# A change to a kernel

A Trainium2 kernel in raw Bass. Each change is traced through the code before it is run; then its result is given, and at the end why.

## The inputs

The reference program's inputs, by name, type and shape:

~~~text
L0_attn_x: float32 [2, 1024, 128]
L0_attn_Wq: float32 [128, 128]
L0_attn_Wk: float32 [128, 128]
L0_attn_Wv: float32 [128, 128]
L0_attn_Wo: float32 [128, 128]
L0_attn_Wd: float32 [1, 128]
L0_attn_bd: float32 [1]
L0_attn_out_scale: float32 [1]
L0_ffn_routers: float32 [4, 128, 16]
L0_ffn_W1: float32 [16, 128, 512]
L0_ffn_W2: float32 [16, 512, 128]
L1_attn_W_ctrl: float32 [128, 864]
L1_attn_b_ctrl: float32 [864]
L1_attn_W_block: float32 [64, 2, 2]
L1_attn_qconv_w: float32 [128, 4]
L1_attn_kconv_w: float32 [128, 4]
L1_attn_vconv_w: float32 [128, 4]
L1_attn_rms_m_w: float32 [8]
L1_attn_rms_v_w: float32 [128]
L1_attn_W_out: float32 [256, 128]
L1_attn_b_out: float32 [128]
L1_ffn_router_w: float32 [8, 128]
L1_ffn_router_b: float32 [8]
L1_ffn_expert_w: float32 [8, 128, 128]
L1_ffn_expert_b: float32 [8, 128]
~~~

## The kernel

This version passes the check below. Parts that the changes do not touch are left out, as marked.

~~~python
import math
import concourse.bass as bass
from concourse import mybir
from contextlib import ExitStack
F32 = mybir.dt.float32
BF16 = mybir.dt.bfloat16
I32 = mybir.dt.int32
ALU = mybir.AluOpType
ACT = mybir.ActivationFunctionType
AX_X = mybir.AxisListType.X
def build(nc, ins, out):
    x_in = ins["L0_attn_x"]
    B, S, D = x_in.shape
    P = 128
    N = B * S
    NT = N // P
    TB = S // P
    routers, W1, W2 = ins["L0_ffn_routers"], ins["L0_ffn_W1"], ins["L0_ffn_W2"]
    L, _, E = routers.shape
    FF = W1.shape[2]
    FC = FF // P
    NS = NT + E - 1
    SCALE = float(D) ** -0.5
    G = 4
    NG = NT // G
    R = 4
    PRE = R + (NS - R) % R
    XW = D + 2
    E1 = ins["L1_ffn_expert_w"].shape[0]
    HD = ins["L1_attn_rms_m_w"].shape[0]
    H = D // HD
    K = ins["L1_attn_qconv_w"].shape[1]
    NCTRL = ins["L1_attn_W_ctrl"].shape[1]
    sizes = [D, D // 2, D, D, D, D, H, H, D]
    OFF = [sum(sizes[:n]) for n in range(len(sizes) + 1)]
    HS = 2
    HP = H // HS
    DP = D // HS
    CH = P // HS
    C = N // CH
    NC = S // C
    CB = 512 // C
    SB = 512 // DP
    XN = 2 * HD * HP * HD
    QR = 4
    JP = P // DP
    CG = 4
    NCG = NC // CG
    VL = 16
    VC = S // VL
    VP = VC // 2
# ... lines 52 to 60 stand in the diff
    READS_AT = NC // 2 + LAG + 1
    LEN_AT, TURN_AT, PROJ_AT = READS_AT + 2, READS_AT + 5, READS_AT + 7
    ROUTE_AT = 1
    HALVES_AT = {4: (0, 1), 6: (2, 3), 7: (4, 5), 8: (6, 7), 15: (14, 15), 20: (20, 21),
                 **{t: (t - 1,) for t in range(9, 15)}, **{t: (t,) for t in range(16, 20)}, **{t: (t + 1,) for t in range(21, C - 1)}}
    EXPERTS_AT = {6: 1, 7: 2, 8: 3, 9: 4, 10: 5, 12: 6, 14: 7, 15: 8, 17: 9, 19: 10, **{2 * t - 2: t for t in range(11, NT)}}
    SUMS_AT = {5: 0, 7: 1, 8: 2, 9: 3, 11: 4, 13: 5, 15: 6, 16: 7, 18: 8, 20: 9, **{2 * t + 1: t for t in range(10, NT - 2)},
# ... lines 68 to 74 stand in the diff
    assert B * NC * HS == P and B * (D // 2) == P and OFF[-1] == NCTRL
    assert VPROJ + 2 * NG < NC and PROJ_AT + 1 < NC
    assert D == P and (NS - PRE) % R == 0 and PRE > R
    xs_dram = [nc.dram_tensor(f"sorted_x{l}", [NS * P, XW], F32, kind="Internal") for l in range(L)]
    y_dram = nc.dram_tensor("results", [N + NS * P, D], F32, kind="Internal")
    with ExitStack() as ctx:
        def sb(name, shape, dt=F32):
            return ctx.enter_context(nc.sbuf_tensor(name, shape, dt))
        def sem(name):
            return ctx.enter_context(nc.semaphore(name))
        PS = ctx.enter_context(nc.psum_tensor("PS", [P, 8, 512], F32))
        W1s = sb("W1s", [P, E * FF])
        W2s = sb("W2s", [P, E * FC * D])
        xres = sb("xres", [P, NT, D])
        xrow = sb("xrow", [P, NT, XW])
        xcur = xrow[:, :, 0:D]
        xT = sb("xT", [P, N])
        slotbuf = sb("slotbuf", [P, 4 * S])
        blank = slotbuf[:, 0:NS * XW].rearrange("p (t d) -> p t d", d=XW)
        qT = sb("qT", [P, N])
        kT = sb("kT", [P, N])
        vtok = sb("vtok", [P, NT, D])
        wdec = sb("wdec", [P, 2, S])
        swt = sb("swt", [P, 2, S])
        retT = sb("retT", [P, S])
        ident = sb("ident", [P, P])
        ltri = sb("ltri", [P, P], BF16)
        ones_bf = sb("ones_bf", [P, P], BF16)
        dist_i = retT[:, :].bitcast(I32)
        dist = sb("dist", [P, S])
        after = sb("after", [P, P])
        row_i = sb("row_i", [P, NS], I32)
        rev_i = sb("rev_i", [P, E], I32)
        rev = sb("rev", [P, E])
        tix_i = sb("tix_i", [P, NS], I32)
        tix = sb("tix", [P, NS])
        one_e = sb("one_e", [P, E])
        rw = sb("rw", [P, L, E])
        rw0 = sb("rw0", [P, E + 1])
        wraw = sb("wraw", [P, 4, D])
# ... lines 115 to 145 left out
        w2st = swt[:, 1, 0:2 * FF].rearrange("p (b f) -> p b f", b=2)
        selbuf = sb("selbuf", [P, NT * 32])
        wc = sb("wc", [P, NCTRL])
        ew_raw = sb("ew_raw", [P, E1, D])
        ewT = sb("ewT", [P, E1 * D])
        ebias = ew_raw[:, 0:G, :]
        rw1 = sb("rw1", [P, E1])
        rb1 = sb("rb1", [P, E1])
        taps = sb("taps", [P, 3, K])
        cosb = sb("cosb", [P, S])
        plane_tmp = sb("plane_tmp", [P, S])
        cbias = sb("cbias", [P, 3])
        pbias = sb("pbias", [P, 5])
        abbias = sb("abbias", [P, 2 * HP])
        ogbias = sb("ogbias", [P, D])
        obias = sb("obias", [P, D])
        wblk = sb("wblk", [P, 4])
        nwblk = sb("nwblk", [P, 4])
        wmrow = sb("wmrow", [1, HD])
        wmrow16 = sb("wmrow16", [1, HS, HD, HP])
        wmcol = sb("wmcol", [P, 1])
        wvcol = sb("wvcol", [P, 1])
        wo_m = sb("wo_m", [P, D])
        wo_v = sb("wo_v", [P, D])
        headsel = sb("headsel", [P, H])
        headmean = sb("headmean", [P, H])
        headof = sb("headof", [P, H])
        headin = sb("headin", [P, HP])
        perm = sb("perm", [P, P])
        seqmean = sb("seqmean", [P, B])
        eps_col = sb("eps_col", [P, 1])
        eps_kq = sb("eps_kq", [P, 1])
        ones_row = sb("ones_row", [1, P])
        abraw = sb("abraw", [P, C, 2 * HP])
        ab = sb("ab", [P, C, 2 * HP])
        nstd = wraw[:, :, :].rearrange("p n d -> p (n d)").rearrange("p (n m) -> p n m", n=2)
        pred = ex[:, :, :].rearrange("p t e -> p (t e)")[:, 0:2 * HD * HP].rearrange("p (c h) -> p c h", h=HP)
        scratch = plane_tmp[:, :]
        vprod = wT[:, :, :].rearrange("p n d -> p (n d)")[:, 0:8 * VC].rearrange("p (r i q c) -> p r i q c", r=2, i=2, q=2)
        yprod = scratch[:, 0:4 * VC].rearrange("p (r i c) -> p r i c", r=2, i=2)
# ... lines 186 to 192 stand in the diff
        lg1 = tcmpbuf[:, :].rearrange("p (n t e) -> p n t e", n=4, e=E1)
        sel = selbuf[:, :].rearrange("p (t e) -> p t e", t=NT)
        rev1 = rev[:, E - E1:E]
        U = 2 * S
        u = [W1s[:, n * U:(n + 1) * U] for n in range(4)] + [W2s[:, n * U:(n + 1) * U] for n in range(4)]
        pre = W1s[:, 0:3 * B * (K - 1 + S)].rearrange("p (n b t) -> p n b t", n=3, b=B)
        post = [u[4], u[5], u[6]]
        squares_of = (u[7], vtok[:, :, :].rearrange("p t d -> p (t d)"))
        u0p, u1p = swt[:, 0, :], swt[:, 1, :]
        angp, kp, cosp = retT[:, :], dist[:, :], cosb[:, :]
        sinp = kp
        cos_part = (plane_tmp[:, :], angp, W1s[:, 7 * S:8 * S], cosp)
        mpl = slotbuf[:, :].rearrange("p (r i t) -> p r i t", r=2, i=2)
        zneg = hbuf[:, :].rearrange("p (r t) -> p r t", r=2)
        Mt = mpl.rearrange("p r i (t c) -> p r i t c", t=VL)
        Zt = zneg.rearrange("p r (t c) -> p r t c", t=VL)
        Kc = qT[:, :].rearrange("p (t h i) -> p t h i", t=C, h=HP)
        Qc = kT[:, :].rearrange("p (t h i) -> p t h i", t=C, h=HP)
        Vc = vtok[:, :, :].rearrange("p t d -> p (t d)").rearrange("p (t h i) -> p t h i", t=C, h=HP)
        bKc = wdec[:, :, :].rearrange("p b (t h i) -> p (b t) h i", h=HP, i=HD)
        xcur_f = xrow[:, :, :].rearrange("p t d -> p (t d)")[:, 0:XN]
        X = [v.rearrange("p (c h i) -> p c h i", h=HP, i=HD) for v in (xcur_f, u[0][:, 0:XN])]
        tmp = u[1][:, 0:XN].rearrange("p (c h i) -> p c h i", h=HP, i=HD)
        aX = u[2][:, 0:XN].rearrange("p (c h i) -> p c h i", h=HP, i=HD)
        qX = [v.rearrange("p (c h i) -> p c h i", h=HP, i=HD)
              for v in (u[3][:, 0:XN], u[3][:, XN:2 * XN], u[1][:, XN:2 * XN], u[2][:, XN:2 * XN])]
        qeffT = u[4].rearrange("p (t c) -> p t c", t=C)
        olocT = swt[:, :, :].rearrange("p b (t c) -> p (b t) c", c=CH)
        PT = qT[:, 0:HD * CH].rearrange("p (i c) -> p i c", i=HD)
        QT = qT[:, HD * CH:2 * HD * CH].rearrange("p (j c) -> p j c", j=HD)
        QT0 = u[2][:, 0:HD * CH].rearrange("p (q m c) -> p q m c", q=HS, c=CH)
        Sall = kT[:, 0:HD * CH].rearrange("p (c j) -> p c j", j=HD)
        BD = u[3][:, U // 2:U // 2 + 2 * B * CG * DP].rearrange("p (n b c m) -> p n b c m", n=2, b=B, c=CG)
        BDS = u[3][:, 0:2 * B * CG * DP].rearrange("p (n b c m) -> p n b c m", n=2, b=B, c=CG)
        gate = u[5].rearrange("p (t d) -> p t d", d=D)
        vproj = u[6].rearrange("p (t d) -> p t d", d=D)
        vT = u[7].rearrange("p (b t) -> p b t", b=B)
        vsq = slotbuf[:, 0:U].rearrange("p (r t) -> p r t", r=2)
        vstd, vinv = mx[:, :].rearrange("p (b t) -> p b t", b=B), first
# ... lines 232 to 341 left out
        vec_done = sem("vec_done")
# ... lines 343 to 454 left out
        def _(pool):
            seq = [0]
            def step(ins_):
                seq[0] += 1
                ins_.then_inc(pool_seq, 1)
                pool.wait_ge(pool_seq, seq[0])
# ... lines 461 to 510 left out
            for l in range(L):
                pool.wait_ge(xs_cleared[l], 16)
                pool.wait_ge(pos_ready, l + 1)
                for t in range(NT):
                    pool.indirect_dma_start(xs_dram[l][:, :], bass.IndirectOffsetOnAxis(ap=pos[:, t:t + 1], axis=0),
                                            xrow[:, t, :], None).then_inc(scattered, 16)
                def put(i, c):
                    k = i * R + c
                    r = c % R
                    ids, results = (k * 2 + 2 * (l * NS + 1), k + (l * NS + 1))
                    if not isinstance(k, int):
                        ids, results = pool.to_reg(ids), pool.to_reg(results)
                    pool.wait_ge(xs_cleared[l], 16)
                    pool.wait_ge(id_ready, ids)
                    pool.wait_ge(y_ev, results)
                    pool.indirect_dma_start(y_dram[:, :], bass.IndirectOffsetOnAxis(ap=slot_id[:, r:r + 1], axis=0),
                                            yring[:, r, :], None).then_inc(y_put[r], 16)
                for k in range(PRE):
                    put(0, k)
                with pool.Fori(0, (NS - PRE) // R) as i:
                    for n in range(R):
                        put(i, PRE + n)
            step(pool.memset(ebias, 0.0))
            step(pool.memset(pre[:, 0, :, 0:K - 1], 0.0))
            step(pool.memset(pre[:, 1, :, 0:K - 1], 0.0))
            pool.memset(pre[:, 2, :, 0:K - 1], 0.0).then_inc(pads, 1)
            pool.wait_ge(xt_tr, NG * (L + 1))
            step(pool.memset(xcur_f, 0.0))
            pool.affine_select(out=X[0], in_=X[0], compare_op=ALU.not_equal, fill=1.0, base=0,
                               pattern=[[1, 2 * HD], [0, HP], [-1, HD]], channel_multiplier=0).then_inc(xstate0, 1)
            def vec_join(m, z, m0, z0, m_out, z_out, n, op):
                for r in range(2):
                    seq[0] += 1
                    pool.tensor_tensor(vprod[:, r, :, :, 0:n], m[:, r, :, :].unsqueeze(2).to_broadcast([P, 2, 2, n]),
                                       m0, ALU.mult).then_inc(pool_seq, 1)
                step(pool.tensor_tensor(yprod[:, :, :, 0:n], m, z0.unsqueeze(1).to_broadcast([P, 2, 2, n]), ALU.mult))
                seq[0] += 1
                pool.tensor_tensor(m_out, vprod[:, :, 0, :, 0:n], vprod[:, :, 1, :, 0:n], ALU.add).then_inc(pool_seq, 1)
                step(pool.tensor_tensor(ysum[:, :, 0:n], yprod[:, :, 0, 0:n], yprod[:, :, 1, 0:n], ALU.add))
                return pool.tensor_tensor(z_out, ysum[:, :, 0:n], z, op)
# ... lines 551 to 556 stand in the diff
                step(pool.tensor_tensor(sq[:, :, 0:4], sq[:, :, 0:4], sq[:, :, 4:8], ALU.add))
                step(pool.tensor_tensor(sq[:, :, 0:2], sq[:, :, 0:2], sq[:, :, 2:4], ALU.add))
                pool.tensor_tensor(nstd[:, n, :], sq[:, :, 0], sq[:, :, 1], ALU.add).then_inc(len2_ready, 1)
            pool.wait_ge(sincos, 2)
            step(pool.tensor_tensor(cosp, cosp, cosp, ALU.mult))
            pool.tensor_scalar(cosp, cosp, -2.0, 1.0, ALU.mult, ALU.add).then_inc(cos_ready, 1)
            squared_lengths(0)
            squared_lengths(1)
            for n in range(4):
                if n == BK_AT:
                    pool.wait_ge(unit_ready, 1)
                    pool.wait_ge(ab_ready, 1)
                    pool.tensor_tensor(bKc, Kc, ab[:, :, HP:2 * HP].unsqueeze(3).to_broadcast([P, C, HP, HD]),
                                       ALU.mult).then_inc(bk_ready, 1)
                r, i = n % 2, n // 2
                pool.wait_ge(prod_ready, n + 1)
                pool.wait_ge(pa_ev, U_EV)
                step(pool.tensor_tensor(mpl[:, r, i, :], mpl[:, r, i, :], (u0p, u1p)[r], ALU.mult))
            pool.wait_ge(pa_ev, C_EV)
            pool.wait_ge(unit_ready, 2)
            for t in range(C):
                pool.wait_ge(x_new, 2 * (t + 1))
                if t >= QR:
                    pool.wait_ge(rT_mm, t - QR + 1)
                pool.tensor_tensor(qX[t % QR], X[(t + 1) % 2], Qc[:, t, :, :].unsqueeze(1).to_broadcast([P, 2 * HD, HP, HD]),
                                   ALU.mult).then_inc(r_ready, 1)
                if t < 4:
                    r = t // 2
                    if t % 2 == 0:
                        step(pool.tensor_scalar(swt[:, r, :], swt[:, r, :], 1.0, None, ALU.subtract))
                    else:
                        pool.tensor_tensor(zneg[:, r, :], zneg[:, r, :], swt[:, r, :], ALU.mult).then_inc(planes_ready, 1)
                        pool.wait_ge(planes_ready, r + 1)
                    if t == 3:
                        step(pool.tensor_scalar(Zt[:, :, 0, :], Zt[:, :, 0, :], -1.0, None, ALU.mult))
                elif t < 4 + VSTEPS:
                    for v in range(1 + (t - 4) * (VL - 1) // VSTEPS, 1 + (t - 3) * (VL - 1) // VSTEPS):
                        vec_step(v)
                elif t == 4 + VSTEPS:
# ... lines 596 to 606 stand in the diff
                pool.wait_ge(ysum_ev, NG)
                pool.wait_ge(gate_ev, NG)
                step(pool.tensor_tensor(vproj[:, tt, :], vproj[:, tt, :], obias[:, :].unsqueeze(1).to_broadcast([P, G, D]), ALU.add))
                step(pool.tensor_tensor(vproj[:, tt, :], vproj[:, tt, :], gate[:, tt, :], ALU.mult))
                pool.tensor_tensor(xres[:, tt, :], xres[:, tt, :], vproj[:, tt, :], ALU.add).then_inc(xg_ready, 1)
            for g in range(NCG - 1):
                if g >= 2:
                    pool.wait_ge(corr_mm, B * CG * (g - 1))
                for b in range(B):
                    pool.wait_ge(s_ready[b], CG * (g + 1) - 1)
                    c0 = b * NC + g * CG
                    pool.tensor_tensor(BDS[:, g % 2, b, :, :].rearrange("p c (j h) -> p (c j) h", h=HP),
                                       Sall[:, c0:c0 + CG, :].rearrange("p c j -> p (c j)").unsqueeze(2).to_broadcast([P, CG * HD, HP]),
                                       headin[:, :].unsqueeze(1).to_broadcast([P, CG * HD, HP]),
                                       ALU.mult).then_inc(bds_ready, 1)
            for n in range(NG):
                result_base(n)
        @block.vector
        def _(dve):
            seq = [0]
            def step(ins_):
                seq[0] += 1
                ins_.then_inc(dve_seq, 1)
                dve.wait_ge(dve_seq, seq[0])
            def mark(ins_):
                seq[0] += 1
                ins_.then_inc(dve_seq, 1)
                return seq[0]
            def norm_mean(n, g):
                tt = slice(g * G, (g + 1) * G)
                if n == 0:
                    dve.wait_ge(ld_x[g], 16)
                else:
                    dve.wait_ge(ld_tok[g], 16 * L)
                    dve.wait_ge(attn_added, B * (TB // G))
                    step(dve.tensor_tensor(xres[:, tt, :], xres[:, tt, :], xcur[:, tt, :], ALU.add))
                step(dve.tensor_reduce(stat[:, 0, tt], xres[:, tt, :], AX_X, ALU.add))
                step(dve.tensor_scalar(stat[:, 0, tt], stat[:, 0, tt], 1.0 / D, None, ALU.mult))
                dve.tensor_tensor(xcur[:, tt, :], xres[:, tt, :], stat[:, 0, tt].unsqueeze(2).to_broadcast([P, G, D]),
                                  ALU.subtract).then_inc(centred, 1)
# ... lines 647 to 652 left out
            def norm_scale(n, g):
# ... lines 654 to 656 left out
                dve.tensor_tensor(xcur[:, tt, :], xcur[:, tt, :], stat[:, 1, tt].unsqueeze(2).to_broadcast([P, G, D]),
# ... lines 658 to 670 left out
            def route(l):
# ... lines 672 to 677 left out
                dve.tensor_tensor(sh[:, :, :], lg[:, :, 0:E], mx[:, :].unsqueeze(2).to_broadcast([P, NT, E]),
                                  ALU.subtract).then_inc(shifted, 1)
                dve.wait_ge(shifted, l + 1)
                step(dve.scalar_tensor_tensor(out=rt[:, :, :], in0=sh[:, :, :], scalar=0.0,
                                              in1=rev[:, :].unsqueeze(1).to_broadcast([P, NT, E]),
                                              op0=ALU.is_ge, op1=ALU.mult))
                step(dve.tensor_reduce(first[:, :], rt[:, :, :], AX_X, ALU.max))
                first_b = first[:, :].unsqueeze(2).to_broadcast([P, NT, E])
# ... lines 686 to 696 left out
                step(dve.scalar_tensor_tensor(out=rt[:, :, :],
                                              in0=ecnt[:, 2, :].unsqueeze(1).to_broadcast([P, NT, E]), scalar=float(P),
# ... lines 699 to 703 left out
                step(dve.tensor_tensor(tcmp[:, :, :], ecnt[:, 1, :].unsqueeze(1).to_broadcast([P, NS, E]),
                                       tix[:, :].unsqueeze(2).to_broadcast([P, NS, E]), ALU.is_le))
# ... lines 706 to 733 left out
            def prepare():
# ... lines 735 to 739 left out
                for q in range(HS):
                    dve.tensor_copy(wmrow16[:, q, :, :], wmrow[:, :].unsqueeze(2).to_broadcast([1, HD, HP])).then_inc(diag_ready, 1)
# ... lines 742 to 767 left out
            for l in range(L):
# ... lines 769 to 777 left out
                elif l == B:
# ... lines 779 to 815 left out
            def unit(n, dst):
# ... lines 817 to 819 left out
                dve.tensor_tensor(v, v, nstd[:, n, :].unsqueeze(2).to_broadcast([P, C * HP, HD]), ALU.mult).then_inc(unit_ready, 1)
# ... lines 821 to 829 left out
            dve.tensor_tensor(abraw[:, :, :], bank().rearrange("p (t h) -> p t h", t=C),
                              abbias[:, :].unsqueeze(1).to_broadcast([P, C, 2 * HP]), ALU.add).then_inc(pd_ev, 1)
# ... lines 832 to 845 left out
            SUM_AT = [(C // NT * G) * (g + 1) + 4 for g in range(NG - 1)]
# ... lines 847 to 851 left out
            def route2():
                dve.tensor_tensor(lg1[:, 0, :, :], bank()[:, 0:NT * E1].rearrange("p (t e) -> p t e", t=NT),
                              rb1[:, :].unsqueeze(1).to_broadcast([P, NT, E1]), ALU.add).then_inc(pd_ev, 1)
                dve.wait_ge(pd_ev, job[0])
                step(dve.tensor_reduce(mx[:, :], lg1[:, 0, :, :], AX_X, ALU.max))
                dve.tensor_tensor(lg1[:, 1, :, :], lg1[:, 0, :, :], mx[:, :].unsqueeze(2).to_broadcast([P, NT, E1]),
                                  ALU.subtract).then_inc(sh1, 1)
                dve.wait_ge(sh1, 1)
            def choose2():
                step(dve.scalar_tensor_tensor(out=lg1[:, 3, :, :], in0=lg1[:, 1, :, :], scalar=0.0,
                                              in1=rev1.unsqueeze(1).to_broadcast([P, NT, E1]),
                                              op0=ALU.is_ge, op1=ALU.mult))
                step(dve.tensor_reduce(first[:, :], lg1[:, 3, :, :], AX_X, ALU.max))
                step(dve.tensor_tensor(lg1[:, 0, :, :], lg1[:, 3, :, :], first[:, :].unsqueeze(2).to_broadcast([P, NT, E1]),
# ... lines 866 to 869 left out
                dve.tensor_tensor(sel[:, :, 0:E1], lg1[:, 0, :, :], wprob[:, :].unsqueeze(2).to_broadcast([P, NT, E1]),
# ... lines 871 to 873 left out
            for t in range(C):
                x, xn = X[t % 2], X[(t + 1) % 2]
                v = Vc[:, t, :, :].rearrange("p h j -> p j h")
                key = Kc[:, t, :, :].unsqueeze(1).to_broadcast([P, HD, HP, HD])
                bkey = bKc[:, t, :, :].unsqueeze(1).to_broadcast([P, HD, HP, HD])
                if t == 0:
                    pred_t = mark(dve.tensor_copy(pred[:, T_, :], Kc[:, 0, :, :].rearrange("p h i -> p i h")))
                    pred_r = mark(dve.tensor_scalar(pred[:, R_, :], v, -1.0, None, ALU.mult))
                    dve.wait_ge(dve_seq, pred_t)
                    outer_t = mark(dve.tensor_tensor(tmp[:, T_, :, :], pred[:, T_, :].unsqueeze(3).to_broadcast([P, HD, HP, HD]),
                                                     bkey, ALU.mult))
                else:
                    dve.wait_ge(x_new, 2 * t)
                    prod_r = mark(dve.tensor_tensor(tmp[:, R_, :, :], x[:, R_, :, :], key, ALU.mult))
                    dve.wait_ge(dve_seq, prod_t)
                    pred_t = mark(dve.tensor_reduce(pred[:, T_, :], tmp[:, T_, :, :], AX_X, ALU.add))
                    dve.wait_ge(dve_seq, prod_r)
                    sum_r = mark(dve.tensor_reduce(pred[:, R_, :], tmp[:, R_, :, :], AX_X, ALU.add))
                    dve.wait_ge(dve_seq, pred_t)
                    outer_t = mark(dve.tensor_tensor(tmp[:, T_, :, :], pred[:, T_, :].unsqueeze(3).to_broadcast([P, HD, HP, HD]),
                                                     bkey, ALU.mult))
                    dve.wait_ge(dve_seq, sum_r)
                    pred_r = mark(dve.tensor_tensor(pred[:, R_, :], pred[:, R_, :], v, ALU.subtract))
                if t == ROUTE_AT:
                    route2()
                elif t == ROUTE_AT + 2:
                    choose2()
                elif t in SUM_AT:
                    expert_sum(SUM_AT.index(t))
                dve.wait_ge(dve_seq, outer_t)
                dve.wait_ge(ax_ready, t + 1)
                if t >= 2:
                    dve.wait_ge(r_ready, t - 1)
                dve.tensor_tensor(xn[:, T_, :, :], aX[:, T_, :, :], tmp[:, T_, :, :], ALU.subtract).then_inc(x_new, 1)
                dve.wait_ge(dve_seq, pred_r)
                outer_r = mark(dve.tensor_tensor(tmp[:, R_, :, :], pred[:, R_, :].unsqueeze(3).to_broadcast([P, HD, HP, HD]),
                                                 bkey, ALU.mult))
                if t < C - 1:
                    dve.wait_ge(x_new, 2 * t + 1)
                    prod_t = mark(dve.tensor_tensor(tmp[:, T_, :, :], xn[:, T_, :, :],
# ... lines 914 to 940 stand in the diff
                elif i == 0:
                    step(dve.tensor_tensor(Zt[:, r, :, :], Zt[:, r, :, :], t4, ALU.add))
                else:
                    for b in range(B):
                        rows = slice(b * P // B, (b + 1) * P // B)
# ... lines 946 to 953 stand in the diff
                                  PT[:, :, b * NC:b * NC + CG].rearrange("p i c -> p c i").unsqueeze(3).to_broadcast([P, CG, HD, HP]),
                                  headin[:, :].unsqueeze(1).unsqueeze(1).to_broadcast([P, CG, HD, HP]),
                                  ALU.mult).then_inc(bd_first, 1)
            dve.wait_ge(trans_ev, 6)
            dve.wait_ge(s0_ready, 1)
            for b in range(B):
                dve.tensor_copy(Sall[:, b * NC + 1, :], QT[:, :, b * NC]).then_inc(s_ready[b], 1)
            def reads(n):
                half = ORDER[n]
                dve.wait_ge(corr_mm, B * (NC // 2 if half % 2 == 0 else NC))
                src = PS[:, half, :].rearrange("p (c t) -> p c t", t=C)
                cc = slice(half * (CH // NG), (half + 1) * (CH // NG))
                dve.tensor_tensor(oT[:, half * 512:(half + 1) * 512].rearrange("p (c t) -> p c t", t=C), src,
                                  olocT[:, :, cc].rearrange("p t c -> p c t"), ALU.add).then_inc(o_ready, 1)
            def lengths(n):
                half = ORDER[n]
                dve.wait_ge(ostd_ready, n + 1)
                dve.reciprocal(oinv[:, half * G * H:(half + 1) * G * H],
                               ostd[:, half * G * H:(half + 1) * G * H]).then_inc(oinv_ready, 1)
            def normed(n):
                half = ORDER[n]
                dve.wait_ge(o_ready, n + 1)
                dve.wait_ge(oinv_tr, n + 1)
                cols = slice(half * 512, (half + 1) * 512)
                dve.scalar_tensor_tensor(out=mT[:, cols], in0=oT[:, cols], scalar=wmcol[:, 0:1], in1=PS[:, half, :],
                                         op0=ALU.mult, op1=ALU.mult).then_inc(m_ready, 1)
            def result(n):
                half = ORDER[n]
                tt = slice(half * G, (half + 1) * G)
                dve.wait_ge(out_mm, n + 1)
                dve.wait_ge(xg_ready, n + 1)
                step(dve.tensor_tensor(xcur[:, tt, :], PS[:, half, :].rearrange("p (t d) -> p t d", t=G), gate[:, tt, :], ALU.mult))
                dve.tensor_tensor(xres[:, tt, :], xres[:, tt, :], xcur[:, tt, :], ALU.add).then_inc(x3_ready, 1)
            for c in range(1, NC - 1):
                for b in range(B):
# ... lines 989 to 1001 stand in the diff
                elif c == VADD:
                    dve.wait_ge(vsq_ready, 2 * B)
                    dve.tensor_tensor(vsq[:, 0, :], vsq[:, 0, :], vsq[:, 1, :], ALU.add).then_inc(vadd_ready, 1)
                elif c == VINV:
                    dve.wait_ge(vstd_ready, 1)
                    dve.reciprocal(vinv[:, :], mx[:, :]).then_inc(vinv_ready, 1)
                for n in range(2):
                    if c == READS_AT + n:
                        reads(n)
                    elif c == LEN_AT + n:
                        lengths(n)
                    elif c == TURN_AT + n:
                        normed(n)
            g = NCG - 1
            dve.wait_ge(corr_mm, B * CG * (g - 1))
            for b in range(B):
                dve.wait_ge(s_ready[b], NC - 1)
                c0 = b * NC + g * CG
                dve.tensor_tensor(BDS[:, g % 2, b, :, :].rearrange("p c (j h) -> p (c j) h", h=HP),
                                  Sall[:, c0:c0 + CG, :].rearrange("p c j -> p (c j)").unsqueeze(2).to_broadcast([P, CG * HD, HP]),
                                  headin[:, :].unsqueeze(1).to_broadcast([P, CG * HD, HP]),
                                  ALU.mult).then_inc(bds_last, 1)
            reads(2)
            reads(3)
            result(0)
            result(1)
            lengths(2)
            lengths(3)
            normed(2)
            normed(3)
            result(2)
            result(3)
        @block.scalar
        def _(act):
            def norm_squares(n, g):
                act.wait_ge(centred, n * NG + g + 1)
                act.activation(xT[:, g * 512:(g + 1) * 512].rearrange("p (t d) -> p t d", t=G),
                               xcur[:, g * G:(g + 1) * G, :], ACT.Square).then_inc(squared, 1)
            def norm_roots(n, g):
# ... lines 1041 to 1116 left out
            def plane(n, dst, func):
                by_chunk = dst.rearrange("p (t c) -> p c t", t=VL)
                for h in range(S // 512):
                    act.activation(by_chunk[:, h * 512 // VL:(h + 1) * 512 // VL, :], bank().rearrange("p (c t) -> p c t", t=VL),
# ... lines 1121 to 1204 left out
            for t in range(C):
# ... lines 1206 to 1234 left out
            act.wait_ge(trans_ev, 6)
            PTb = PT.rearrange("p i (b c) -> p b c i", b=B)
            def vec_proj(half):
                act.wait_ge(vp_mm, half + 1)
                act.wait_ge(vinv_ready, 1)
                g = ORDER[half]
                for t in range(g * G, (g + 1) * G):
                    o = act.activation(vproj[:, t, :], PS[:, 6 + half % 2, t % G * D:(t % G + 1) * D],
                                       ACT.Copy, scale=vinv[:, t:t + 1])
                o.then_inc(vp_ev, 1)
            def squares(n):
                half = ORDER[n]
                act.wait_ge(o_ready, n + 1)
                act.activation(osq[:, half * 512:(half + 1) * 512], oT[:, half * 512:(half + 1) * 512],
                               ACT.Square).then_inc(osq_ready, 1)
            def roots(n):
                half = ORDER[n]
                act.wait_ge(oms_mm, n + 1)
                act.activation(ostd[:, half * G * H:(half + 1) * G * H], PS[:, half, 0:G * H], ACT.Sqrt,
                               bias=eps_col[:, 0:1]).then_inc(ostd_ready, 1)
            def spread(n):
                half = ORDER[n]
                act.wait_ge(oinv_ready, n + 1)
                act.activation(oinvx[:, half * 512:(half + 1) * 512].rearrange("p (n j h) -> p n j h", j=HD, h=HP),
                               oinv[:, half * G * H:(half + 1) * G * H].rearrange("p (n h) -> p n h", h=HP)
                               .unsqueeze(2).to_broadcast([P, G * HS, HD, HP]), ACT.Copy).then_inc(oinvx_ready, 1)
            def blocks(g):
                if g >= 2:
                    for b in range(B):
                        act.wait_ge(scan_mm[b], CG * (g - 1) - 1)
                for h in range(HP):
                    o = act.activation(BD[:, g % 2, :, :, h::HP], PTb[:, :, g * CG:(g + 1) * CG, :],
                                       ACT.Copy, scale=headin[:, h:h + 1])
                o.then_inc(bd_ready, 1)
            def vec_square(r):
                for b in range(B):
                    act.wait_ge(v_ready, B * r + b + 1)
                    act.activation(vsq[b * P // B:(b + 1) * P // B, r, :], vT[r * P // 2:(r + 1) * P // 2, b, :],
                                   ACT.Square).then_inc(vsq_ready, 1)
            blocks(1)
            reads_evac(C // G - 1)
            blocks(2)
            blocks(3)
            vec_square(0)
            blocks(4)
            vec_square(1)
            blocks(5)
            act.wait_ge(vms_mm, 1)
            act.activation(vstd[:, :], PS[:, 6, 0:NT].rearrange("p (t b) -> p b t", b=B), ACT.Sqrt,
                           bias=eps_col[:, 0:1]).then_inc(vstd_ready, 1)
            blocks(6)
            vec_proj(0)
            squares(0)
            blocks(7)
            squares(1)
            vec_proj(1)
            roots(0)
            spread(0)
            roots(1)
            vec_proj(2)
            spread(1)
            vec_proj(3)
            for n in range(2, NG):
                squares(n)
            for n in range(2, NG):
                roots(n)
                spread(n)
        @block.tensor
        def _(pe):
            def tokens_T(l, g):
                if l % L == 0:
                    pe.wait_ge(layer_x, l // L * NG + g + 1)
                else:
                    pe.wait_ge(ld_tok[g], 16 * l)
                if g >= 2:
                    pe.wait_ge(xt_ready, l * NG + g - 1)
                for t in range(G):
                    m = pe.transpose(PS[:, g % 2, t * P:(t + 1) * P], xcur[:, g * G + t, :], ident[:, :])
                m.then_inc(xt_tr, 1)
            def logits(l):
                ne = E + 1 if l == 0 else E
                rhs = rw0[:, :] if l == 0 else rw[:, l, :]
                for t in range(NT):
                    if t % G == 0:
                        pe.wait_ge(xt_ready, l * NG + t // G + 1)
                    m = pe.matmul(PS[:, 2, t * ne:(t + 1) * ne], xT[:, t * P:(t + 1) * P], rhs, start=True, stop=True)
                m.then_inc(logits_mm, 1)
            def ranks(l):
                pe.wait_ge(hot_ready, l + 1)
                pe.matmul(PS[:, 3, 0:NT * E], ltri[:, :], hot[:, :, :].rearrange("p t e -> p (t e)"),
                          start=True, stop=False)
                for t in range(NT - 1):
                    later = PS[:, 3, (t + 1) * E:NT * E].rearrange("p (t e) -> p t e", e=E)
                    pe.matmul(later, ones_bf[:, :], hot[:, t:t + 1, :].to_broadcast([P, NT - 1 - t, E]),
                              start=False, stop=(t == NT - 2))
                for t in range(NT):
                    m = pe.matmul(PS[:, 4, 0:E], ones_bf[:, :], hot[:, t, :], start=(t == 0), stop=(t == NT - 1))
                m.then_inc(rank_mm, 1)
            def qkv():
                pe.wait_ge(w_ready, 1)
                for n in range(3 * NG):
                    if n >= 3:
                        pe.wait_ge(qkv_ready, n - 2)
                    bank = PS[:, 5 + n % 3, :]
                    g = n % NG
# ... lines 1340 to 1419 left out
            for l in range(L):
# ... lines 1421 to 1434 left out
                elif l == B:
# ... lines 1436 to 1456 left out
            def plane(first_col, stride):
                for h in range(S // 512):
                    o = abank()
                    for b in range(B):
                        m = pe.matmul(o[b * 64:(b + 1) * 64, :], wc[:, first_col:first_col + 63 * stride + 1:stride],
# ... lines 1462 to 1466 left out
            def by_step(v, t):
                return v.rearrange("p (c t) -> p t c", t=C)[:, t, :]
# ... lines 1469 to 1492 left out
            for t in range(C):
# ... lines 1494 to 1530 left out
            def transitions():
                pe.wait_ge(x_new, 2 * C)
                x = X[C % 2]
# ... lines 1534 to 1538 left out
                pe.wait_ge(rT_ev, C // G - 1)
# ... lines 1540 to 1562 left out
            for t in range(C):
# ... lines 1564 to 1584 left out
                if 1 <= t < C - 1:
                    reads(t - 1)
            transitions()
            def correct(b, c):
                g = c // CG
                if c == 0 and b == 0:
                    pe.wait_ge(rT_ev, C // G)
# ... lines 1592 to 1597 left out
                for q in range(HS):
                    m = pe.matmul(PS[part_rows(q), ch // CB, (ch % CB) * C:(ch % CB + 1) * C], BDS[part_rows(q), g % 2, b, c % CG, :],
# ... lines 1600 to 1608 left out
            def vec_proj(n, tiles):
                if n == 0:
                    pe.wait_ge(vstd_ready, 1)
                if n >= 2:
                    pe.wait_ge(vp_ev, n - 1)
                b = n % 2
                for t in tiles:
                    tb = ORDER[n] % 2 * G + t
                    m = pe.matmul(PS[:, 6 + b, t * D:(t + 1) * D], vT[:, b, tb * P:(tb + 1) * P], wo_v[:, :],
                                  start=True, stop=True)
                if t == G - 1:
                    m.then_inc(vp_mm, 1)
# ... lines 1621 to 1643 left out
            for c in range(1, NC - 1):
                if c == 1:
                    pe.wait_ge(bd_first, B)
                elif c % CG == 0:
# ... lines 1648 to 1656 left out
                if c <= 2:
                    reads(C - 3 + c)
                if VSUM <= c < VSUM + 2:
                    vec_squares(range((c - VSUM) * TB // 2, (c - VSUM + 1) * TB // 2))
                if VPROJ <= c < VPROJ + 2 * NG:
                    n, k = (c - VPROJ) // 2, (c - VPROJ) % 2
                    vec_proj(n, range(k * G // 2, (k + 1) * G // 2))
                for n in range(2):
                    if c == READS_AT + 1 + n:
                        mean_squares(n)
                    elif c == TURN_AT - 1 + n:
                        turn(n)
                    elif c == PROJ_AT + n - 1:
# ... lines 1670 to 1704 left out
~~~

## The check

Each version is built for the chip and then run in the instruction-level simulator with its race detector on. The run must end, and the outputs must be finite and agree with the reference within bounds. A version can fail by a data race, a semaphore race, a deadlock, NaN or inf, wrong values, a read of memory that it has not written, or a refusal by the build. The simulator fills memory that was never written with NaN and refuses most reads of bytes that still belong to an earlier tile.

## Change 1, to the kernel above

~~~diff
--- before.py
+++ after.py
@@ -52,9 +52,7 @@
     ORDER = (0, 2, 1, 3)
     LAG = 5
     VQ = VP // 2
-    VEARLY, VPER = 4, 3
-    VFILL = 1 + -(-(VQ - 1 - VEARLY) // VPER)
-    VFINAL = VFILL + 2
+    VFINAL = 2
     VADD = VFINAL + 9
     VSUM, VINV = VADD + 1, VADD + 4
     VPROJ = VINV + 1
@@ -68,7 +66,8 @@
                2 * NT - 2: NT - 2, 2 * NT - 1: NT - 1}
     SELT_AT = 4
     BK_AT = 2
-    VSTEPS = C - 8
+    VSTEPS = C - 12
+    VPER = 3
     U_EV = 5 * NG + 3 * 2
     V_EV = U_EV + NG
     C_EV = V_EV + 2 * 2
@@ -186,7 +185,6 @@
         ysum = scratch[:, 4 * VC:6 * VC].rearrange("p (r c) -> p r c", r=2)
         mpair = scratch[:, 6 * VC:6 * VC + 4 * VP].rearrange("p (r i c) -> p r i c", r=2, i=2)
         zpair = scratch[:, 8 * VC:8 * VC + 2 * VP].rearrange("p (r c) -> p r c", r=2)
-        yfill = scratch[:, 9 * VC:9 * VC + 2 * VP].rearrange("p (r c) -> p r c", r=2)
         mquad = scratch[:, 10 * VC:10 * VC + 4 * VQ].rearrange("p (r i c) -> p r i c", r=2, i=2)
         zquad = scratch[:, 11 * VC:11 * VC + 2 * VQ].rearrange("p (r c) -> p r c", r=2)
         y0 = sb("y0", [P, 2, VC])
@@ -551,6 +549,20 @@
             def vec_step(t):
                 step(vec_join(Mt[:, :, :, t, :], Zt[:, :, t, :], Mt[:, :, :, t - 1, :], Zt[:, :, t - 1, :],
                               Mt[:, :, :, t, :], Zt[:, :, t, :], VC, ALU.subtract))
+            def vec_start(k):
+                a, c = 4 * k, 4 * k + 4
+                step(pool.tensor_tensor(yprod[:, :, :, 0], mquad[:, :, :, k], y0[:, :, a].unsqueeze(1).to_broadcast([P, 2, 2]),
+                                        ALU.mult))
+                step(pool.tensor_tensor(ysum[:, :, 0], yprod[:, :, 0, 0], yprod[:, :, 1, 0], ALU.add))
+                step(pool.tensor_tensor(y0[:, :, c], ysum[:, :, 0], zquad[:, :, k], ALU.add))
+            def vec_fill(stride):
+                if stride == 4:
+                    n, m, z = VQ, mpair[:, :, :, 0::2], zpair[:, :, 0::2]
+                else:
+                    n, m, z = VP, Mt[:, :, :, VL - 1, 0::2], Zt[:, :, VL - 1, 0::2]
+                step(pool.tensor_tensor(yprod[:, :, :, 0:n], m, y0[:, :, 0::stride].unsqueeze(1).to_broadcast([P, 2, 2, n]), ALU.mult))
+                step(pool.tensor_tensor(ysum[:, :, 0:n], yprod[:, :, 0, 0:n], yprod[:, :, 1, 0:n], ALU.add))
+                return pool.tensor_tensor(y0[:, :, stride // 2::stride], ysum[:, :, 0:n], z, ALU.add)
             def squared_lengths(n):
                 pool.wait_ge(sq_ready, NG * (n + 1))
                 sq = squares_of[n].rearrange("p (m i) -> p m i", i=HD)
@@ -596,11 +608,17 @@
                     m, z = Mt[:, :, :, VL - 1, :], Zt[:, :, VL - 1, :]
                     step(vec_join(m[:, :, :, 1::2], z[:, :, 1::2], m[:, :, :, 0::2], z[:, :, 0::2], mpair, zpair, VP, ALU.add))
                 elif t == 5 + VSTEPS:
-                    vec_join(mpair[:, :, :, 1::2], zpair[:, :, 1::2], mpair[:, :, :, 0::2], zpair[:, :, 0::2], mquad, zquad, VQ,
-                             ALU.add).then_inc(vec_done, 1)
+                    step(vec_join(mpair[:, :, :, 1::2], zpair[:, :, 1::2], mpair[:, :, :, 0::2], zpair[:, :, 0::2], mquad, zquad, VQ,
+                                  ALU.add))
+                    step(pool.memset(y0[:, :, 0], 0.0))
+                elif t > 5 + VSTEPS:
+                    for k in range(VPER * (t - 6 - VSTEPS), min(VPER * (t - 5 - VSTEPS), VQ - 1)):
+                        vec_start(k)
             pool.wait_ge(r_ready, C)
             step(pool.memset(Sall[:, 0:1, :], 0.0))
             pool.memset(Sall[:, NC:NC + 1, :], 0.0).then_inc(s0_ready, 1)
+            step(vec_fill(4))
+            vec_fill(2).then_inc(vec_done, 1)
             def result_base(n):
                 tt = slice(ORDER[n] * G, (ORDER[n] + 1) * G)
                 pool.wait_ge(vp_ev, n + 1)
@@ -914,27 +932,10 @@
                                                     Kc[:, t + 1, :, :].unsqueeze(1).to_broadcast([P, HD, HP, HD]), ALU.mult))
                 dve.wait_ge(dve_seq, outer_r)
                 dve.tensor_tensor(xn[:, R_, :, :], aX[:, R_, :, :], tmp[:, R_, :, :], ALU.subtract).then_inc(x_new, 1)
-            def vec_start(k):
-                if k == 0:
-                    step(dve.memset(y0[:, :, 0], 0.0))
-                    dve.wait_ge(vec_done, 1)
-                a, c = 4 * k, 4 * k + 4
-                step(dve.scalar_tensor_tensor(out=y0[:, :, c], in0=mquad[:, :, 0, k], scalar=y0[:, 0, a:a + 1],
-                                              in1=zquad[:, :, k], op0=ALU.mult, op1=ALU.add))
-                step(dve.scalar_tensor_tensor(out=y0[:, :, c], in0=mquad[:, :, 1, k], scalar=y0[:, 1, a:a + 1],
-                                              in1=y0[:, :, c], op0=ALU.mult, op1=ALU.add))
-            def vec_fill(stride):
-                if stride == 4:
-                    n, m, z = VQ, mpair[:, :, :, 0::2], zpair[:, :, 0::2]
-                else:
-                    n, m, z = VP, Mt[:, :, :, VL - 1, 0::2], Zt[:, :, VL - 1, 0::2]
-                to = y0[:, :, stride // 2::stride]
-                for i in range(2):
-                    step(dve.tensor_tensor(yfill[:, :, 0:n], m[:, :, i, :],
-                                           y0[:, i, 0::stride].unsqueeze(1).to_broadcast([P, 2, n]), ALU.mult))
-                    step(dve.tensor_tensor(to, yfill[:, :, 0:n], z if i == 0 else to, ALU.add))
             def vec_final(n):
                 r, i = n // 4, n // 2 % 2
+                if n == 0:
+                    dve.wait_ge(vec_done, 1)
                 t4 = sinp.rearrange("p (t c) -> p t c", t=VL)
                 if n % 2 == 0:
                     step(dve.tensor_tensor(t4, Mt[:, r, i, :, :], y0[:, i, :].unsqueeze(1).to_broadcast([P, VL, VC]), ALU.mult))
@@ -946,8 +947,6 @@
                         dve.tensor_tensor(vT[r * P // 2:(r + 1) * P // 2, b, :].rearrange("p (c t) -> p t c", t=VL),
                                           Zt[rows, r, :, :], t4[rows, :, :], ALU.add).then_inc(v_ready, 1)
                     dve.wait_ge(v_ready, B * (r + 1))
-            for k in range(VEARLY):
-                vec_start(k)
             dve.wait_ge(trans_ev, 5)
             for b in range(B):
                 dve.tensor_tensor(BD[:, 0, b, :, :].rearrange("p c (i h) -> p c i h", h=HP),
@@ -989,13 +988,7 @@
                     dve.wait_ge(scan_mm[b], c)
                     dve.tensor_tensor(Sall[:, b * NC + c + 1, :], PS[:, 4 + b, 0:HD], QT[:, :, b * NC + c],
                                       ALU.add).then_inc(s_ready[b], 1)
-                for k in range(VEARLY + VPER * (c - 1), VEARLY + VPER * c):
-                    if k < VQ - 1:
-                        vec_start(k)
-                if c == VFILL:
-                    vec_fill(4)
-                    vec_fill(2)
-                elif c == VFILL + 1:
+                if c == 1:
                     expert_sum(NG - 1)
                 elif VFINAL <= c < VFINAL + 8:
                     vec_final(c - VFINAL)
~~~

### Trace

1. The diff, hunk by hunk.
 - Constants: `VEARLY`, the old `VPER` and `VFILL` go, and `VFINAL = 2`. `VADD`, `VSUM`, `VINV`, `VPROJ` move with it.
 - `VSTEPS = C - 12`, `VPER = 3`: the Pool step schedule changes.
 - `yfill` view (scratch at 9*VC) is removed.
 - New Pool `vec_start` and `vec_fill`: `yprod`, `ysum`, `y0`, `mquad`, `zquad`, `mpair`, `zpair`, `Mt`, `Zt`.
 - Pool t loop: the quad join becomes a `step`, then `y0` memset and starts. After the `Sall` memsets come both fills, and `vec_done` moves to the last.
 - Vector: `vec_start` and `vec_fill` are removed, and `vec_final(0)` waits `vec_done`.
 - The early starts are dropped before `trans_ev` 5.
 - Chunk loop: starts and fills are dropped, and `expert_sum(NG - 1)` runs at c == 1.

2. Sizes. `B * (D // 2) == P` with D = 128 gives B = 2. `B * NC * HS == P` gives NC = 32. `ORDER` and `result(0..3)` give NG = 4, so NT = 16, N = 2048, S = 1024, C = 32. Then VC = 64, VP = 32, VQ = 16, CG = 4, NCG = 8. Before: VFILL = 5, VFINAL = 7, VADD = 16, VSUM = 17, VINV = 20, VPROJ = 21. After: VFINAL = 2, VADD = 11, VSUM = 12, VINV = 15, VPROJ = 16. READS_AT stays 16 + 5 + 1 = 22. The asserts hold: 16 + 8 = 24 < 32.

3. Pool schedule. VSTEPS = 20: t = 4 gives range(1, 1), t = 23 gives v = 15, so v covers 1..15. The pair join is at t = 24 and the quad join at 25. Starts: t = 26 does k = 0..2, t = 30 does 12..14, t = 31 does none. Fifteen starts write y0 at 4..60, all that `0::4` needs beside the zeroed column 0. No index is missing.

4. Are the new operands legal and right? `y0[:, :, a].unsqueeze(1)` broadcast to [P, 2, 2] runs over r with i last, matching `mquad[:, :, :, k]`; the sum takes i = 0 and i = 1, then `zquad`. The fills use [P, 2, 2, 16] and [P, 2, 2, 32] within `yprod`'s VC width of 64. Everything lies in SBUF, which the Trainium skill requires of GpSimd since it cannot reach PSUM. Shapes close.

5. Can a Pool read see stale bytes? In `vec_start` and `vec_fill` each product, sum and add, except the add of `vec_fill(2)`, is wrapped in `step`, which waits on `pool_seq`. The quad join's own z is now stepped too. `vec_fill(2).then_inc(vec_done, 1)` is last, and `vec_final(0)` has `dve.wait_ge(vec_done, 1)`. This orders `y0`, `Mt`, `Zt` for the Vector engine. The removed waits took only removed reads with them.

6. Is `slotbuf` safe as `vsq`? `vsq[:, 0]` covers mpl r = 0, i = 0, which ScalarE writes after `v_ready`, raised once the r = 0 reads are over. `vsq[:, 1]` covers r = 0, i = 1, written after `v_ready` 3 and 4. The fill's `Mt` reads precede `vec_done`. Closed by those counts.

7. `expert_sum(3)` at c == 1: its body is left out. The printed `SUMS_AT` puts the last tensor sum at t = 31, before `transitions()`, so the tensor work comes earlier in that queue. Nothing printed goes against the move.

8. Does the earlier Vector schedule block against ScalarE? At c = 11 Vector waits `vsq_ready` 4. ScalarE's `vec_square(1)` sits behind `blocks(4)`, which waits `scan_mm[b]` >= 4 * 3 - 1 = 11. Vector's own c = 11 addition has already waited for 11, so this passes exactly at the limit. At c = 15 Vector waits `vstd_ready`; ScalarE's square root sits behind `blocks(5)`, needing 15, and behind `vms_mm`, produced at c = 13. That also passes.

9. Does TensorE's earlier `vec_proj` block? Tensor runs n = (c - 16) // 2: n = 0 at c = 16, 17; n = 1 at 18, 19; n = 2 at 20, 21; n = 3 at 22, 23. The wait is `if n >= 2: pe.wait_ge(vp_ev, n - 1)`. At c = 20 it needs vp_ev 1. ScalarE's order is `blocks(6)`, `vec_proj(0)`. `blocks(6)` needs scan_mm 19, reached at c = 19, so vp_ev becomes 1 and c = 20, 21 go through.

10. At c = 22, n = 3 needs vp_ev 2, raised by ScalarE's `vec_proj(1)`. The lines ahead of that are `squares(0)`, `blocks(7)`, `squares(1)`. `blocks(7)` has `act.wait_ge(scan_mm[b], CG * (g - 1) - 1)` = 4 * 6 - 1 = 23. Can scan_mm reach 23 while TensorE stands in iteration 22? The scan lines themselves are left out, but Vector's `dve.wait_ge(scan_mm[b], c)` and the reuse wait in `blocks` (slot g - 2 ends at chunk 4(g - 1) - 1) both fix one increment per b and c. The loop's `c % CG == 0` test places chunk c's scan in iteration c. The 23rd comes in iteration 23, behind the blocked wait.

11. Is another route open? `squares(1)` also needs o_ready 2, from `reads(1)` at Vector's c = READS_AT + 1 = 23, after `scan_mm` 23; that is blocked as well. ScalarE's queue is strict FIFO by the Trainium skill's TensorE page, and its waits sit in program order, so `vec_proj(1)` cannot pass `blocks(7)`. TensorE's reordering there concerns weight loads only, so the scan of c = 23 cannot overtake. In the old code n = 3 fell at c = 27, after scan 23 and `reads(1)`, which explains why the same lines ran.

12. Weighing: the Pool arithmetic, ordering and buffer reuse hold. The moved VPROJ closes a cycle on every schedule: TensorE at c = 22 waits vp_ev 2, ScalarE waits scan_mm 23 in `blocks(7)`, and that scan stands behind TensorE's wait. The forecast is a deadlock.

Verdict before the run: it deadlocks (chance of passing: 3 in 100).

### Result

The version deadlocked.

~~~text
DeadlockException: Deadlock detected!
simulate(): machine quiescent with 52 timeline(s) still parked — deadlock:
  core 0 I-1724: parked on SemWait { wait: SyncWait { sync_type: semaphore, id: 210, ant_name: Some("corr_mm"), wait_mode: sem_ge_imm, wait_value: Some(40), wait_reg: None }, receive_overhead_ns: 8 }
  core 0 I-4309: parked on SemWait { wait: SyncWait { sync_type: semaphore, id: 205, ant_name: Some("scan_mm0"), wait_mode: sem_ge_imm, wait_value: Some(23), wait_reg: None }, receive_overhead_ns: 7 }
  core 0 I-485: parked on SemWait { wait: SyncWait { sync_type: semaphore, id: 239, ant_name: Some("x3_ready"), wait_mode: sem_ge_imm, wait_value: Some(1), wait_reg: None }, receive_overhead_ns: 0 }
[cut]
~~~

## Trying a fix

Steps 10 and 11 found it: `scan_mm0` at 23 fits `blocks(7)` and Vector's c = 23; `corr_mm` at 40 fits Pool's g = 6, `x3_ready` a later consumer; the rest is cut. The third `vp_ev` wait must follow iteration 23, so `VPROJ` has to be at least 18.

~~~diff
--- before.py
+++ after.py
@@ -56,5 +56,5 @@
     VADD = VFINAL + 9
     VSUM, VINV = VADD + 1, VADD + 4
-    VPROJ = VINV + 1
+    VPROJ = VINV + 3
     READS_AT = NC // 2 + LAG + 1
     LEN_AT, TURN_AT, PROJ_AT = READS_AT + 2, READS_AT + 5, READS_AT + 7
~~~

Projection 2 now starts at c = 22 and needs `vp_ev` 1, available after scan 19 and the first projection at c = 19. Projection 3 starts at c = 24, after scan 23 lets `blocks(7)` and `reads(1)` pass; projection 1 ended at c = 21. The assert gives 26 < 32, and `turn` at 26 and 27 follows all projections. The remaining risk is a left-out wait or a later buffer hazard that the deadlock hid; neither looks likely. Chance of passing: 86 in 100.

The patched version passed the check.

The pass confirms that delaying the projections by two trips breaks the cycle; it was not run on a chip. The patch cures it and gives up two of the five trips by which the projections had moved, keeping the earlier `VSUM` and `VINV`. "`VPROJ` has to be at least 18" is not shown: 17 would put the wait in iteration 23, and whether scan 23 is issued ahead of it rests on left-out lines.

## Why change 1 failed

The deciding rule is that a wait in an in-order queue may not depend on work queued behind it, directly or through another engine's queue. It comes from the printed waits and the Trainium skill's strict FIFO for ScalarE. The old `VPROJ` of 21 kept these lines apart, five trips later, with ScalarE's order the same. A chip would hang on the same semaphores (not run).

The trace in hindsight. The forecast was right, and by the real cause. Steps 10 and 11 decided it, and they hold.

Step 10 inferred the placement of the scan, whose own lines are left out, from the printed waits around it; the deadlock and the pass with a later `VPROJ` agree with it. Step 7 rested on the unseen body of `expert_sum`. The patched version differs from the failing one only in `VPROJ`, so the Pool code of steps 3 to 6 and the move in step 7 passed the check with it, though no run tested them alone.

To carry over. When a stage constant moves one engine's work to earlier loop trips, recompute for each moved wait the trip in which it falls, and check that the engine which answers it has nothing queued ahead that needs work which the waiting engine issues only behind that wait, in the same trip or a later one.
